# A change to a kernel

A Trainium2 kernel in raw Bass. Each change is traced through the code before it is run; then its result is given, and at the end why.

## The inputs

The reference program's inputs, by name, type and shape:

~~~text
L0_attn_u: float32 [2, 4096, 256]
L0_attn_pre_norm_w: float32 [256]
L0_attn_in_proj_w: float32 [768, 256]
L0_attn_short_w: float32 [768, 1, 3]
L0_attn_short_b: float32 [768]
L0_attn_log_poles: float32 [256, 16, 1]
L0_attn_residues: float32 [256, 16]
L0_attn_D_skip: float32 [256]
L0_attn_out_proj_w: float32 [256, 256]
L0_attn_post_norm_w: float32 [256]
L0_attn_l1_w: float32 [672, 256]
L0_attn_l2_w: float32 [672, 256]
L0_attn_l3_w: float32 [256, 672]
L0_ffn_W1: float32 [1024, 256]
L0_ffn_b1: float32 [1024]
L0_ffn_W2: float32 [256, 1024]
L0_ffn_b2: float32 [256]
L0_ffn_scale: float32 []
~~~

## The kernel

This version passes the check below. Parts that the changes do not touch are left out, as marked.

~~~python
from contextlib import ExitStack
import concourse.bass as bass
from concourse import mybir
ALU = mybir.AluOpType
ACT = mybir.ActivationFunctionType
F32 = mybir.dt.float32
F32R = mybir.dt.float32r
P = 128
B, L, D = 2, 4096, 256
TOKENS = B * L
KB = D // P
STATES = 16
TAPS = 3
ZB = 3 * D // P
CH = P
COLS = TOKENS // CH
BC = L // CH
FF = 672
FULL, REST = FF // P, FF % P
FB = FULL + 1
H = 1024
HB = H // P
EPS_LN, EPS_RMS = 1e-5, 1e-6
TA = 512
CA = TA // P
UA = TOKENS // TA
GC = P // STATES
GROUPS = D // GC
BCONSTS = 12
FIRST = GROUPS // 2
QUAD = 4
TOEPS_EARLY = 6
TC = 256
CC = TC // P
UC = TOKENS // TC
UCB = UC // B
LORA = 4
def valid(n, units):
    return 0 <= n < units
def wait(eng, sem, value):
    if value > 0:
        eng.wait_ge(sem, value)
def aggregate_after(dve, vector, mark, sem, value):
    dve.wait_ge(sem, value)
    vector.memset(mark, 0.0)
def toeplitz_rows(taps_dram, g):
    return bass.AP(taps_dram.tensor, 2 * CH * GC * g, [[1, P], [2 * CH, GC], [1, CH]])
def toep_early(v, g):
    home = (v["wl3"] + v["wl1"] + v["wl2"])[g]
    return home[:].rearrange("p m o -> p (m o)")[:, 0:GC * CH].rearrange("p (c t) -> p c t", t=CH).bitcast(F32)
def build(nc, x, pre_w, in_w, short_w, short_b, lp_chan, lp_group, lp_flat, res_chan, res_group,
          d_skip, out_w, post_w, l1_w, l2_w, l3_w, w1, b1, w2, b2, scale, out):
    x2_dram = nc.dram_tensor("x2_scratch", (P, KB, TOKENS), F32, kind="Internal").ap()
    taps_dram = nc.dram_tensor("taps_scratch", (D, 2 * CH), F32, kind="Internal").ap()
    toep_dram = nc.dram_tensor("toep_scratch", (GROUPS - TOEPS_EARLY, P, GC, CH), F32, kind="Internal").ap()
    lora_dram = nc.dram_tensor("lora_scratch", (4 * LORA, D), F32, kind="Internal").ap()
    with ExitStack() as whole:
        def sb(ctx, name, shape, dt=F32):
            return ctx.enter_context(nc.sbuf_tensor(name, shape, dt))
        def ps(ctx, name, shape):
            return ctx.enter_context(nc.psum_tensor(name, shape, F32))
        def sem(ctx, name):
            return ctx.enter_context(nc.semaphore(name))
        ident = sb(whole, "ident", [P, P])
        neg_half = sb(whole, "neg_half", [P, 2, CA])
        neg_one = sb(whole, "neg_one", [P, CC])
        norm_scale = sb(whole, "norm_scale", [P, 2, COLS])
        norm_shift = sb(whole, "norm_shift", [P, 2, COLS])
        x2s = sb(whole, "x2s", [P, KB, TC])
        x2_in = sem(whole, "x2_in")
        y_first = [sem(whole, f"y_first{i}") for i in range(3)]
        yin = sb(whole, "yin", [P, KB, TC])
        mark = sb(whole, "mark", [P, 1])
        seq = sb(whole, "seq", [P, P, KB, COLS])
        wout = [sb(whole, f"wout_{s}", [P, KB, D], F32R) for s in "hl"]
        wl1 = [sb(whole, f"wl1_{s}", [P, KB, FULL * P], F32R) for s in "hl"]
        wl2 = [sb(whole, f"wl2_{s}", [P, KB, FULL * P], F32R) for s in "hl"]
        wrest = [sb(whole, f"wrest_{s}", [P, KB, 2 * REST], F32R) for s in "hl"]
        wl3 = [sb(whole, f"wl3_{s}", [P, FULL, D], F32R) for s in "hl"]
        wstack = sb(whole, "wstack", [3 * REST, D], F32R)
        with ExitStack() as early:
            lpg = sb(early, "lpg", [P, GROUPS])
            rg = sb(early, "rg", [P, GROUPS])
            lpb_first = sb(early, "lpb_first", [P, FIRST * P])
            collect_first = sb(early, "collect_first", [P, QUAD * P])
            to_end = sb(early, "to_end", [P, 1])
            ahead = sb(early, "ahead", [P, CH])
            own = sb(early, "own", [P, 2, KB * B, BC])
            own_high = sb(early, "own_high", [P, 2, KB * B, BC])
            later = sb(early, "later", [P, 2, KB * B, BC])
            x2_out = [sem(early, f"x2_out{i}") for i in range(2)]
            poles_in = sem(early, "poles_in")
            bconst = sem(early, "bconst")
            collect_early = sem(early, "collect_early")
            toep_early_in = sem(early, "toep_early_in")
            toep_written = sem(early, "toep_written")
# ... lines 97 to 99 left out
def phase_a(nc, whole, sb, ps, sem, v):
# ... lines 101 to 103 left out
    POWERS = 16
    FIRST_POWERS, LAST_POWERS = 18, 3
    ROWS_HERE = 2
    OVER, SLOTS, XBUFS = TAPS - 1, 4, 3
    ORDER = (2, 4, 3, 5, 0, 1)
    NORMED = {2: (0,), 4: (1,), 5: (2, 3)}
    with ExitStack() as ctx:
# ... lines 111 to 126 left out
        both = sb(ctx, "both", [P, CA, 2])
# ... lines 128 to 133 left out
        zt = [sb(ctx, f"zt_{s}", [P, 2, KB, TA], F32R) for s in "hl"]
# ... lines 135 to 148 left out
        S = {n: sem(ctx, "a_" + n) for n in names.split()}
        CHAIN = 9
        x_rows = v["x"].rearrange("(n c p) d -> n p c d", c=CA, p=P)
        def sums(m, u):
            return x2c[:, u % 2, m] if m < KB else conv[:, m - KB]
        def sums_of(m, u, tap):
            at = TAPS - 1 - tap
            return sums(m, u)[:, at:at + TA]
        def slot(b):
            return ps_z[b % SLOTS]
        def opens(u):
            return u % (UA // B) == 0
        def steps():
            return range(-2, UA + 2)
        def powers_at(n, i=0):
            if n is None:
                return range(FIRST_POWERS)
            if not 0 <= n <= LAST_POWERS:
                return range(0)
            at = FIRST_POWERS + 2 * (2 * n + i // 3)
            return range(at, min(at + 2, KB * STATES))
        def matrices_at(u):
            steps_left, count = UA - LAST_POWERS - 3, GROUPS - TOEPS_EARLY
            i = u - LAST_POWERS - 3
            return range(TOEPS_EARLY + i * count // steps_left, TOEPS_EARLY + (i + 1) * count // steps_left)
        def rows_done(u):
            return CA * (u + 1) - ROWS_HERE
# ... lines 176 to 178 left out
            def load_rows(u):
                if u >= XBUFS:
                    sp.wait_ge(S["zn_done"], rows_done(u - XBUFS))
                    sp.wait_ge(S["zn_first"], ROWS_HERE)
                sp.dma_start(xa[:, u % XBUFS], x_rows[u]).then_inc(x_in[u % XBUFS], 16)
# ... lines 184 to 282 left out
            def carry(u, j):
                pool.wait_ge(S["xv_done"], KB * u + j + 1)
                pair = conv[:].rearrange("p (a k) t -> p k a t", k=KB)[:, j]
                over = pair[:, :, TA:]
                if opens(u + 1):
                    biases = sbias[:, KB:].rearrange("p (a k) -> p k a", k=KB)[:, j]
                    over = biases.unsqueeze(2).broadcast_to([P, KB, OVER])
                nc.gpsimd.tensor_copy(pair[:, :, 0:OVER], over).then_inc(S["carried"], 1)
            def carry_x2(u):
                pool.wait_ge(S["x2_done"], u + 1)
                pool.wait_ge(S["conv_done"], ZB * (u + 1))
                wait(pool, x2_out[1 - u % 2], 16 * ((u + 1) // 2))
                over = x2c[:, u % 2, :, TA:]
                if opens(u + 1):
                    over = sbias[:, 0:KB].unsqueeze(2).broadcast_to([P, KB, OVER])
                nc.gpsimd.tensor_copy(x2c[:, 1 - u % 2, :, 0:OVER], over).then_inc(S["x2_carried"], 1)
# ... lines 299 to 323 left out
            def powers(steps):
                for i in steps:
                    wait(act, S["tap_sum"], i - POWERS + 1)
                    s, kb = divmod(i, KB)
                    nc.scalar.activation(pole_pow[:, i % POWERS], back[:], ACT.Exp,
                                         scale=lpc[:, kb, s:s + 1]).then_inc(S["tap_exp"], 1)
            def norm_rows(u, chunks):
                act.wait_ge(x_in[u % XBUFS], 16 * (u // XBUFS + 1))
                act.wait_ge(S["root_done"], 2 * u + 1)
                wait(act, S["zt_done"], KB * (u - 1))
                for c in chunks:
                    col = u * CA + c
                    nc.scalar.activation(zn[:, u % 2, c], xa[:, u % XBUFS, c], ACT.Identity,
                                         scale=norm_scale[:, 1, col:col + 1],
                                         bias=norm_shift[:, 1, col:col + 1]).then_inc(S["zn_done"], 1)
            def turned_high(u, b):
                act.wait_ge(S["zt_done"], KB * u + b + 1)
                wait(act, S["z_mm"], ZB * (u - 1))
                nc.scalar.activation(zt[0][:, u % 2, b], ps_t[b][:], ACT.Copy).then_inc(S["zh_done"], 1)
# ... lines 343 to 358 left out
            def gate_rows(u, j):
                act.wait_ge(S["xt_done"], KB * u + j + 1)
                nc.scalar.activation(seq[:, :, j, u * CA:(u + 1) * CA],
                                     ps_x[j][:].rearrange("p c h -> p h c"), ACT.Copy).then_inc(S["xs_done"], 1)
# ... lines 363 to 394 left out
            def measure(u, c):
                if c == 0:
                    dve.wait_ge(x_in[u % XBUFS], 16 * (u // XBUFS + 1))
                    wait(dve, S["chain"], CHAIN * (u - 2) + 2)
                nc.vector.bn_stats(stats[:, u % 2, c], xa[:, u % XBUFS, c]).then_inc(S["bn_done"], 1)
            def long_taps(steps):
                dve.wait_ge(S["taps_ready"], 1)
                for i in steps:
                    s, kb = divmod(i, KB)
                    dve.wait_ge(S["tap_exp"], i + 1)
                    wait(dve, S["tap_sum"], i - KB + 1)
                    nc.vector.scalar_tensor_tensor(taps[:, kb, 0:CH], pole_pow[:, i % POWERS],
                                                   rc[:, kb, s:s + 1], taps[:, kb, 0:CH],
                                                   ALU.mult, ALU.add).then_inc(S["tap_sum"], 1)
            def skip_tap():
                dve.wait_ge(S["tap_sum"], KB * STATES)
                for k in range(KB):
                    nc.vector.tensor_tensor(taps[:, k, CH - 1:CH], taps[:, k, CH - 1:CH],
                                            dsk[:, k:k + 1], ALU.add).then_inc(S["taps_ready"], 1)
            def turned_low(u, b):
                dve.wait_ge(S["zh_done"], KB * u + b + 1)
                high = zt[0][:, u % 2, b]
                nc.vector.tensor_tensor(zt[1][:, u % 2, b], ps_t[b][:], high.bitcast(F32), ALU.subtract
                                        ).then_inc(S["zl_done"], 1)
            def add_tap(u, i, tap, done):
                m, b = ORDER[i], ZB * u + i
                nc.vector.scalar_tensor_tensor(sums_of(m, u, tap), slot(b)[:], sw[:, m, tap:tap + 1],
                                               sums_of(m, u, tap), ALU.mult, ALU.add).then_inc(S[done], 1)
            def norm_here(c):
                nc.vector.tensor_scalar(zn[:, 0, c], xa[:, 0, c], norm_scale[:, 1, c:c + 1],
                                        norm_shift[:, 1, c:c + 1], ALU.mult, ALU.add).then_inc(S["zn_first"], 1)
# ... lines 426 to 470 left out
            def turn_rows(u, b):
                pe.wait_ge(S["zn_done"], rows_done(u))
                pe.wait_ge(S["zn_first"], ROWS_HERE)
                if u > 0:
                    pe.wait_ge(S["zl_done"], KB * (u - 1) + b + 1)
                for c in range(CA):
                    mm = nc.tensor.transpose(ps_t[b][:, c * P:(c + 1) * P], zn[:, u % 2, c, b * P:(b + 1) * P], ident[:])
                mm.then_inc(S["zt_done"], 1)
            def turn_gated(u, j):
                pe.wait_ge(S["xv_done"], KB * u + j + 1)
                wait(pe, S["xs_done"], KB * (u - 1) + j + 1)
                for c in range(CA):
                    mm = nc.tensor.transpose(ps_x[j][:, c], xv[:, j, c * P:(c + 1) * P], ident[:])
                mm.then_inc(S["xt_done"], 1)
# ... lines 485 to 497 left out
            def keep_running(dst, count):
                for _ in range(count):
                    nc.tensor.transpose(dst, ident[:], ident[:])
# ... lines 501 to 535 left out
def phase_b(nc, sb, ps, sem, v):
# ... lines 537 to 539 left out
    TOEPS, HALF = 8, P // 2
    PAIRS = GC // KB
    SIDES, TURNS = 2, GROUPS // 2
    SEAM = TURNS - 2
    QUADS, DEPTH, Y_BANKS = GROUPS // QUAD, 2 * QUAD, 3
    with ExitStack() as ctx:
# ... lines 546 to 553 left out
        raw = sb(ctx, "raw", [P, 2, KB, FF])
# ... lines 555 to 574 left out
        def gather_first(eng, k, c, pairs, done):
            row = k * COLS + c
            eng.dma_start(v["yin"][pairs, k, c * CH:(c + 1) * CH],
                          seq[row:row + 1, pairs].rearrange("p i k c -> p i (k c)")).then_inc(done, 16)
        def taken(n):
            return seq[:, n * SIDES * PAIRS:(n + 1) * SIDES * PAIRS].rearrange(
                "p (h r a) k c -> p r h (a k c)", h=SIDES, r=2)
# ... lines 582 to 584 left out
            def load(g):
                k = g - TOEPS_EARLY
                if k >= TOEPS:
                    sp.wait_ge(toep_mm, g - TOEPS + 1)
                sp.dma_start(toep[:, k % TOEPS], v["toep_dram"][k]).then_inc(toep_in[k % TOEPS], 16)
# ... lines 590 to 607 left out
        def _(pool):
            wout, wl3, wrest, wstack = v["wout"], v["wl3"], v["wrest"], v["wstack"]
            def flat(i):
                return raw[:, i].rearrange("p k f -> p (k f)")
            def load(k, dst, src):
                pool.dma_start(dst, src).then_inc(raw_in[k % 2], 16)
            def load_l(k, w):
                load(k, raw[:, k % 2], w.rearrange("(k p) f -> p k f", p=P))
            raw_out = raw[:, 0, :, 0:D]
            raw_l3 = flat(1)[:, 0:FULL * D].rearrange("p (m o) -> p m o", o=D)
            raw_stack = raw[0:3 * REST, 0, 0, 0:D]
            pool.dma_start(post[:], v["post_w"]).then_inc(post_in, 16)
            for i in range(2):
                pool.wait_ge(toep_in[i], 16)
            load_l(0, v["l2_w"])
            load_l(1, v["l1_w"])
            pool.wait_ge(post_in, 16)
            count = 0
            for k, (dst, at) in enumerate(((v["wl2"], 0), (v["wl1"], REST))):
                pool.wait_ge(raw_in[k], 16)
                for kk in range(KB):
                    nc.gpsimd.tensor_scalar(raw[:, k, kk], raw[:, k, kk], post[:, kk:kk + 1], 1.0,
                                            ALU.mult, ALU.mult).then_inc(split, 1)
                count += KB
                pool.wait_ge(split, count)
                pool.wait_ge(toep_mm, TOEPS_EARLY)
                parts = ((raw[:, k, :, 0:FULL * P], [w[:] for w in dst]),
                         (raw[:, k, :, FULL * P:], [w[:, :, at:at + REST] for w in wrest]))
                for piece, (high, low) in parts:
                    nc.gpsimd.tensor_copy(high, piece).then_inc(split, 1)
                    count += 1
                    pool.wait_ge(split, count)
                    nc.gpsimd.tensor_tensor(low, piece, high.bitcast(F32), ALU.subtract
                                            ).then_inc(split, 1)
                    count += 1
                pool.wait_ge(split, count)
                if k == 0:
                    load(0, raw_out, v["out_w"].rearrange("(k p) o -> p k o", p=P))
                else:
                    load(1, raw_l3, v["l3_w"][0:FULL * P].rearrange("(m p) o -> p m o", p=P))
            for k, (stage, high, low) in enumerate(((raw_out, wout[0][:], wout[1][:]),
                                                    (raw_l3, wl3[0][:], wl3[1][:]))):
                pool.wait_ge(raw_in[k], 32)
                nc.gpsimd.tensor_copy(high, stage).then_inc(split, 1)
                count += 1
                pool.wait_ge(split, count)
# ... lines 654 to 673 left out
        def _(act):
            act.wait_ge(poles_in, 48)
            act.wait_ge(bconst, BCONSTS)
            def gather(q):
                wait(act, s_mm, q - 1)
                first = q * QUAD
                if first < FIRST:
                    poles = lpb_first[:, first * P:(first + QUAD) * P]
                else:
                    act.wait_ge(poles_more, 16)
                    poles = lpb[:, (first - FIRST) * P:(first - FIRST + QUAD) * P]
                nc.scalar.activation(collect[:, q % 2], poles, ACT.Exp, scale=to_end[:, 0:1]
                                     ).then_inc(collect_done, 1)
            def decays(q):
                for g in range(q * QUAD, (q + 1) * QUAD):
                    wait(act, scan_done, g - DEPTH + 1)
                    nc.scalar.activation(decay[:, g % DEPTH], later[:].rearrange("p a c j -> p (a c j)"),
                                         ACT.Copy, scale=pole_chunk[:, g:g + 1]).then_inc(decay_done, 1)
            def spreads(q):
                wait(act, y_mm, QUAD // SIDES * (q - 1))
                for g in range(q * QUAD, (q + 1) * QUAD):
                    nc.scalar.activation(spread[:, g % DEPTH], ahead[:], ACT.Exp, scale=lpg[:, g:g + 1]
                                         ).then_inc(spread_done, 1)
            def take(n):
                act.wait_ge(y_mm, n + 1)
                if n < SEAM:
                    nc.scalar.activation(taken(n), ps_y[n % Y_BANKS][:], ACT.Copy).then_inc(y_done, 1)
                else:
                    nc.scalar.activation(taken(n)[:, 0], ps_y[n % Y_BANKS][:, 0], ACT.Copy).then_inc(y_done, 1)
            nc.scalar.activation(pole_chunk[:], lpg[:], ACT.Exp, scale=float(CH)).then_inc(pole_done, 1)
            act.wait_ge(pole_done, 1)
# ... lines 705 to 722 left out
        def _(dve):
# ... lines 724 to 727 left out
            for g in range(GROUPS):
# ... lines 729 to 738 left out
                nc.vector.tensor_tensor_scan(state[:, at].rearrange("p a c -> p (a c)"), decay[:, at],
                                             inflow[:, at].rearrange("p a c -> p (a c)"), 0.0,
                                             ALU.mult, ALU.add).then_inc(scan_done, 1)
            for n in range(SEAM, TURNS):
                dve.wait_ge(y_mm, n + 1)
                nc.vector.tensor_copy(taken(n)[:, 1], ps_y[n % Y_BANKS][:, 1]).then_inc(y_last, 1)
        @block.tensor
        def _(pe):
# ... lines 747 to 761 left out
            def out_of(g, j):
                return ps_y[g // SIDES % Y_BANKS][:, j // 2, g % SIDES, (j % 2) * P:(j % 2 + 1) * P]
            def inside(n):
                wait(pe, y_done, n - Y_BANKS + 1)
                for g in range(n * SIDES, (n + 1) * SIDES):
# ... lines 767 to 772 left out
                    for j in range(PAIRS):
                        for i in range(KB):
                            mm = nc.tensor.matmul(out_of(g, j)[i * HALF:(i + 1) * HALF],
                                                  seq[:, g * PAIRS + j, i], matrix[:, KB * j + i],
                                                  start=(g % SIDES == 0 and j % 2 == 0), stop=False,
                                                  skip_group_check=True)
                    mm.then_inc(toep_mm, 1)
            def from_states(n):
                pe.wait_ge(spread_done, (n + 1) * SIDES)
                pe.wait_ge(scan_done, (n + 1) * SIDES)
                for g in range(n * SIDES, (n + 1) * SIDES):
                    at = g % DEPTH
                    for a in range(2):
                        for r in range(2):
                            rows = slice(r * HALF, (r + 1) * HALF)
                            mm = nc.tensor.matmul(out_of(g, 2 * r + a), state[rows, at, a], spread[rows, at],
                                                  start=False, stop=(a == 1 and g % SIDES == SIDES - 1),
                                                  skip_group_check=True)
                mm.then_inc(y_mm, 1)
            states_of(0)
            for q in range(QUADS):
# ... lines 794 to 803 left out
def phase_c(nc, sb, ps, sem, v):
# ... lines 805 to 807 left out
    wrest, wstack = v["wrest"], v["wstack"]
    x2_dram, lora_dram, yin = v["x2_dram"], v["lora_dram"], v["yin"]
    FFN_AT, OUT_AT, KEPT = 2, 3, 3
    LAST, HIGHS_FIRST = UC - 1, 6
    PASSES = ((0, 0), (0, 1), (1, 0))
    PASSES_T = ((0, 0), (1, 0), (0, 1))
    ACT_HIGHS = FB - 2
    RING = 4
    FIRST_OUT = (14, 5, 3)
    BEFORE_TURN = {0: (8, 7, 8, 6), 2: (0, 0, 0, 6), 3: (0, 5, 0, 4), 19: (0, 5, 5, 5)}
    BEFORE_HIGH = {0: 9, 1: 10, 2: 10, 3: 9, 19: 9}
    BEFORE_LOW = {1: 13, 2: 7, 3: 13, 19: 10}
    BEFORE_DOWN = {0: (6, 6), 1: (4, 4)}
    HIDS = 3
    with ExitStack() as ctx:
# ... lines 823 to 835 left out
        yt = [sb(ctx, f"yt_{s}", [P, KB, TC], F32R) for s in "hl"]
        yrow = sb(ctx, "yrow", [P, 2, CC, D])
        rows = sb(ctx, "rows", [P, CC, D])
        zt = [sb(ctx, f"mt_{s}", [P, KB, TC], F32R) for s in "hl"]
        xt = [sb(ctx, f"xt_{s}", [P, KB, TC], F32R) for s in "hl"]
        gate = sb(ctx, "gate", [P, 2, TC])
        prod = sb(ctx, "prod", [P, 2, TC])
        pt = [sb(ctx, f"pt_{s}", [P, FULL, TC], F32R) for s in "hl"]
# ... lines 844 to 846 left out
        ht = [sb(ctx, f"ht_{s}", [P, HB, TC], F32R) for s in "hl"]
        even = sb(ctx, "even", [P, LORA, D])
        frow = sb(ctx, "frow", [P, CC, D])
        odd = sb(ctx, "odd", [P, KB, 2 * LORA])
        bn = sb(ctx, "bn", [P, 3, CC, 6])
        mva = sb(ctx, "mva", [P, CC, 2])
        mvx = sb(ctx, "mvx", [P, CC, 2])
        mvf = sb(ctx, "mvf", [P, CC, 2])
        sc = sb(ctx, "sc", [P, 4, CC])
        mean_a = sb(ctx, "mean_a", [P, KEPT, CC])
        shift = sb(ctx, "shift", [P, 3, CC])
        sums = sb(ctx, "sums", [P, CC])
        mark_act = sb(ctx, "mark_act", [P, 1])
        ps_t = ps(ctx, "ps_rt", [P, KB, TC])
        ps_o = ps(ctx, "ps_o", [P, CC, D])
        ps_m = ps(ctx, "ps_m", [P, CC, D])
        ps_w = ps(ctx, "ps_w", [P, CC, D])
        ring = [ps(ctx, f"ps_ring{i}", [P, 2, TC]) for i in range(RING)]
        names = """xa_in xb_in rows_out consts_in base2_in y_in yf_done yh_done yl_done o_mm
                   xhat_done yrow_done
                   squared rms_arg rms_done zm_done zt_mm zh_done zl_done ml_mm gate_done prod_done
                   ph_done high_here pl_done stacked m_mm a_done a_stat a_var a_scale a_mean x1_done x_stat x_var
                   x_scale xn_done xt_mm xh_done xl_done h_mm hid_done hh_even hh_odd hl_done w2_mm f_done
                   f_stat f_var f_scale f_shift f_norm f_bare x_bare out_done lora_out even_in odd_done weight_add
                   weight_high weight_low1 weight_low2"""
        S = {n: sem(ctx, "c_" + n) for n in names.split()}
        S["x2_in"] = v["x2_in"]
        base1_in = [sem(ctx, f"c_base1_in{q}") for q in range(LORA)]
        x_rows = v["x"].rearrange("(n c p) d -> n p c d", c=CC, p=P)
        out_rows = v["out"].rearrange("(n c p) d -> n p c d", c=CC, p=P)
        PIECES = LORA + KB
        ADDS = 2 * LORA * KB
        def piece(i):
            if i < LORA:
                span = slice(i * D, (i + 1) * D)
                return base1[:, :, span], we1[0][:, :, span], we1[1][:, :, span]
            return [w.rearrange("p (r j) o -> p j r o", j=KB)[:, i - LORA]
                    for w in (base2[:], we2[0][:], we2[1][:])]
        def product_views(m):
            if m < FULL:
                return pt[0][:, m], prod[:, m % 2], pt[1][:, m]
            return pstack[0:REST], prod[0:REST, m % 2], pstack[2 * REST:]
        def steps():
            return range(-1, UC + OUT_AT)
        def batch_of_rows(n):
            return (n - 1) // UCB if valid(n - 1, UC) and (n - 1) % UCB == 0 else None
        def batch_of_weights(n):
            return batch_of_rows(n - 1)
        def late(w):
            return valid(w, UC) and w % UCB == 0
        block = ctx.enter_context(nc.Block())
        @block.sync
        def _(sp):
            def load_base1(made):
                for q in range(LORA):
                    span = slice(q * D, (q + 1) * D)
                    wait(sp, S["h_mm"], HB * (UCB * made - 1) + (q + 1) * D // P)
                    sp.dma_start(base1[:, :, span], v["w1"].rearrange("(k p) h -> p k h", p=P)[:, :, span]
                                 ).then_inc(base1_in[q], 16)
            def load_base2(made):
                wait(sp, S["w2_mm"], UCB * made)
                sp.dma_start(base2[:], v["w2"].rearrange("(m p) o -> p m o", p=P)).then_inc(S["base2_in"], 16)
            def load_even(bank):
                sp.dma_start(even[:], bass.AP(lora_dram.tensor, 2 * bank * D, [[0, P], [2 * D, LORA], [1, D]])
                             ).then_inc(S["even_in"], 16)
            def load_y(n):
                for k in range(KB):
                    for c in range(CC):
                        row = k * COLS + n * CC + c
                        sp.dma_start(yin[:, k, c * CH:(c + 1) * CH],
                                     seq[row:row + 1].rearrange("p i k c -> p i (k c)")).then_inc(S["y_in"], 16)
            sp.dma_start(xa[:], x_rows[0]).then_inc(S["xa_in"], 16)
            for n in steps():
# ... lines 920 to 947 left out
                if n == -1:
# ... lines 949 to 951 left out
                    sp.dma_start(b1s[:], v["b1"]).then_inc(S["consts_in"], 16)
                    sp.dma_start(b2s[:], bass.AP(v["b2"].tensor, 0, [[0, P], [1, D]])).then_inc(S["consts_in"], 16)
                    sp.dma_start(scale_s[:], bass.AP(v["scale"].tensor, 0, [[0, P], [1, 1]])
                                 ).then_inc(S["consts_in"], 16)
# ... lines 956 to 963 left out
            def inverse_root(var, to, done, n):
                pool.wait_ge(S[var], n + 1)
                nc.gpsimd.tensor_tensor(sc[:, to], sc[:, to], neg_half[:, 0, 0:CC], ALU.pow
                                        ).then_inc(S[done], 1)
# ... lines 968 to 997 left out
        def _(act):
            def high_parts(made, pieces):
                for i in pieces:
                    adds = KB * (i + 1) if i < LORA else LORA * (KB + i - LORA + 1)
                    act.wait_ge(S["weight_add"], ADDS * made + adds)
                    src, high, low = piece(i)
                    nc.scalar.activation(high, src, ACT.Copy).then_inc(S["weight_high"], 1)
            def load_table(function):
                nc.scalar.activation(mark_act[:], neg_half[:, 0, 0:1], function)
            def first_norm(n):
                act.wait_ge(S["xa_in"], 16 * (n + 1))
                for c in range(CC):
                    col = n * CC + c
                    nc.scalar.activation(xa[:, c], xa[:, c], ACT.Identity, scale=ln_scale[:, col:col + 1],
                                         bias=ln_shift[:, col:col + 1]).then_inc(S["xhat_done"], 1)
            def product_high(n, m):
                act.wait_ge(S["prod_done"], FB * n + m + 1)
                if m == 0:
                    wait(act, S["m_mm"], n)
                high, src = product_views(m)[:2]
                nc.scalar.activation(high, src, ACT.Copy).then_inc(S["ph_done"], 1)
            def mlp_gate(n, m):
                act.wait_ge(S["ml_mm"], FB * n + m + 1)
                wait(act, S["prod_done"], FB * n + m - 1)
                rows_of = slice(0, P) if m < FULL else slice(REST, 2 * REST)
                nc.scalar.activation(gate[rows_of, m % 2], ring[m % RING][rows_of, 0],
                                     ACT.Gelu_apprx_tanh).then_inc(S["gate_done"], 1)
            def last_norm(w, c):
                act.wait_ge(S["f_shift"], 3 * (w + 1))
                act.wait_ge(S["f_stat"], 2 * CC * (w + 1))
                nc.scalar.activation(frow[:, c], frow[:, c], ACT.Identity, scale=sc[:, 2, c:c + 1],
                                     bias=shift[:, 2, c:c + 1]).then_inc(S["f_norm"], 1)
            def hidden(h):
                if h == 0:
                    act.wait_ge(S["consts_in"], 16 * 3)
                wait(act, S["w2_mm"], h)
                for m in range(HB):
                    b = HB * h + m
                    act.wait_ge(S["h_mm"], b + 1)
                    block_of = ring[(m + 2) % RING][:, 0]
                    if m % 2 == 0 and m > 0:
                        nc.scalar.activation(ht[0][:, m], block_of, ACT.Gelu, bias=b1s[:, m:m + 1]
                                             ).then_inc(S["hh_even"], 1)
                    wait(act, S["hl_done"], b - HIDS + 1)
                    nc.scalar.activation(hid[:, m % HIDS], block_of, ACT.Gelu,
                                         bias=b1s[:, m:m + 1]).then_inc(S["hid_done"], 1)
                    if m == 1:
                        act.wait_ge(S["hid_done"], b)
                        nc.scalar.activation(ht[0][:, 0], hid[:, 0], ACT.Copy).then_inc(S["hh_even"], 1)
            for n in steps():
                u, h, w = n - 1, n - FFN_AT, n - OUT_AT
# ... lines 1049 to 1068 left out
                if valid(u, UC):
                    act.wait_ge(S["xt_mm"], u + 1)
                    wait(act, S["h_mm"], HB * u)
                    nc.scalar.activation(xt[0][:], ps_t[:], ACT.Copy).then_inc(S["xh_done"], 1)
                if valid(n + 1, UC):
                    act.wait_ge(S["yrow_done"], n + 2)
                    wait(act, S["rms_arg"], n + 1)
                    wait(act, S["xt_mm"], n)
                    if made is not None:
                        act.wait_ge(S["lora_out"], 16 * (made + 1))
                    for c in range(CC):
                        nc.scalar.activation(rows[:, c], yrow[:, (n + 1) % 2, c], ACT.Square,
                                             accum_out=sums[:, c:c + 1]).then_inc(S["squared"], 1)
                    act.wait_ge(S["rms_done"], n + 2)
                    for c in range(CC):
                        nc.scalar.activation(rows[:, c], yrow[:, (n + 1) % 2, c], ACT.Copy,
                                             scale=sc[:, 3, c:c + 1]).then_inc(S["zm_done"], 1)
                    if valid(h, UC):
                        load_table(ACT.Gelu_apprx_tanh)
                    act.wait_ge(S["zt_mm"], n + 2)
                    wait(act, S["ml_mm"], FB * (n + 1))
                    nc.scalar.activation(zt[0][:], ps_t[:], ACT.Copy).then_inc(S["zh_done"], 1)
                    if not valid(n, UC):
                        load_table(ACT.Gelu_apprx_tanh)
# ... lines 1093 to 1098 left out
        def _(dve):
            def measure(src, kind, stat):
                for c in range(CC):
                    nc.vector.bn_stats(bn[:, kind, c], src[:, c]).then_inc(S[stat], 1)
            def aggregate(kind, mv, stat, var, n):
                aggregate_after(dve, nc.vector, mark[:], S[stat], 2 * CC * n + CC)
                for c in range(CC):
                    nc.vector.bn_aggr(mv[:, c], bn[:, kind, c]).then_inc(S[stat], 1)
                dve.wait_ge(S[stat], 2 * CC * (n + 1))
                nc.vector.tensor_scalar(sc[:, kind], mv[:, :, 1], EPS_LN, None, ALU.add
                                        ).then_inc(S[var], 1)
            def split_low(low, src, high, done):
                nc.vector.tensor_tensor(low, src, high.bitcast(F32), ALU.subtract).then_inc(S[done], 1)
# ... lines 1112 to 1119 left out
                    dve.wait_ge(S["x2_in"], 16 * (n + 1))
                    back = yin[:].rearrange("p b (c t) -> p (b c) t", t=CH)[:, :, ::-1]
                    ordered = x2s[:].rearrange("p b (c t) -> p (b c) t", t=CH)
                    nc.vector.tensor_tensor(ordered, back, ordered, ALU.mult).then_inc(S["yf_done"], 1)
                elif part == 1:
                    dve.wait_ge(S["yf_done"], n + 1)
                    wait(dve, S["o_mm"], n)
                    nc.vector.tensor_copy(yt[0][:], x2s[:]).then_inc(S["yh_done"], 1)
                else:
                    dve.wait_ge(S["yh_done"], n + 1)
                    split_low(yt[1][:], x2s[:], yt[0][:], "yl_done")
            def mlp_product(n, m):
                b = FB * n + m
                dve.wait_ge(S["gate_done"], b + 1)
                wait(dve, S["pl_done"], b - 1)
                if m < FULL:
                    value, gated = ring[m % RING][:, 1], gate[:, m % 2]
                else:
                    value, gated = ring[m % RING][0:REST, 0], gate[REST:2 * REST, m % 2]
                nc.vector.tensor_tensor(product_views(m)[1], value, gated, ALU.mult
                                        ).then_inc(S["prod_done"], 1)
                if m > 0:
                    product_low(n, m - 1)
                if m == FB - 1:
                    product_low(n, m)
            def product_low(n, m):
                high, src, low = product_views(m)
                if m < ACT_HIGHS:
                    dve.wait_ge(S["ph_done"], ACT_HIGHS * n + m + 1)
                else:
                    dve.wait_ge(S["prod_done"], FB * n + m + 1)
                    nc.vector.tensor_copy(high, src).then_inc(S["high_here"], 1)
                    dve.wait_ge(S["high_here"], (FB - ACT_HIGHS) * n + m - ACT_HIGHS + 1)
                if m == FULL:
                    nc.vector.tensor_copy(pstack[REST:2 * REST], src).then_inc(S["stacked"], 1)
                split_low(low, src, high, "pl_done")
            def second_rows(u):
                dve.wait_ge(S["x_scale"], u + 1)
                wait(dve, S["zt_mm"], min(u + 2, UC))
                wait(dve, S["xt_mm"], u)
                for c in range(CC):
                    nc.vector.tensor_scalar(rows[:, c], x1[:, u % KEPT, c], mvx[:, c, 0:1],
                                            sc[:, 1, c:c + 1], ALU.subtract, ALU.mult
                                            ).then_inc(S["xn_done"], 1)
            def hidden_low(h, m):
                b = HB * h + m
                if m % 2:
                    dve.wait_ge(S["hid_done"], b + 1)
                    if m == 1:
                        wait(dve, S["w2_mm"], h)
                    nc.vector.tensor_copy(ht[0][:, m], hid[:, m % HIDS]).then_inc(S["hh_odd"], 1)
                    dve.wait_ge(S["hh_odd"], HB // 2 * h + m // 2 + 1)
                else:
                    dve.wait_ge(S["hh_even"], HB // 2 * h + m // 2 + 1)
                    dve.wait_ge(S["hid_done"], b + 1)
                split_low(ht[1][:, m], hid[:, m % HIDS], ht[0][:, m], "hl_done")
            def scaled_odd(made):
                dve.wait_ge(S["xl_done"], UCB * made + 1)
                dve.wait_ge(S["consts_in"], 16 * 3)
                cols = [t[:, :, 2:2 + 4 * LORA:2].bitcast(F32) for t in xt]
                nc.vector.tensor_tensor(odd[:], cols[0], cols[1], ALU.add).then_inc(S["odd_done"], 1)
                dve.wait_ge(S["odd_done"], 2 * made + 1)
                nc.vector.tensor_scalar(odd[:], odd[:], scale_s[:, 0:1], None, ALU.mult
                                        ).then_inc(S["odd_done"], 1)
            def add_rank_one(weights, row, col):
                nc.vector.scalar_tensor_tensor(weights, row, col, weights, ALU.mult, ALU.add
                                               ).then_inc(S["weight_add"], 1)
            def up_weights(made, q):
                dve.wait_ge(S["odd_done"], 2 * made + 2)
                dve.wait_ge(S["even_in"], 32 * made + 16)
                dve.wait_ge(base1_in[q], 16 * (made + 1))
                for kb in range(KB):
                    add_rank_one(base1[:, kb, q * D:(q + 1) * D], even[:, q], odd[:, kb, q:q + 1])
            def down_weights(made, i):
                dve.wait_ge(S["even_in"], 32 * made + 32)
                dve.wait_ge(S["base2_in"], 16 * (made + 1))
                span = D // LORA
                for q in range(LORA):
                    add_rank_one(piece(i)[0][:, :, q * span:(q + 1) * span],
                                 even[:, q].rearrange("p (a r) -> p r a", r=LORA),
                                 odd[:, i - LORA, LORA + q:LORA + q + 1])
            def low_part(made, i, done):
                dve.wait_ge(S["weight_high"], PIECES * made + i + 1)
                src, high, low = piece(i)
                split_low(low, src, high, done)
            def last_sum(w):
                if w == 0:
                    dve.wait_ge(S["consts_in"], 16 * 3)
                dve.wait_ge(S["w2_mm"], w + 1)
                wait(dve, S["rows_out"], 16 * w)
                nc.vector.tensor_tensor(frow[:], ps_w[:], b2s[:].unsqueeze(1).broadcast_to([P, CC, D]),
                                        ALU.add).then_inc(S["f_done"], 1)
                dve.wait_ge(S["f_done"], w + 1)
                measure(frow[:], 2, "f_stat")
            def last_variance(w):
                wait(dve, S["f_norm"], CC * w)
                aggregate(2, mvf, "f_stat", "f_var", w)
            def last_chunks(w):
# ... lines 1218 to 1222 left out
                for c, bank in enumerate((ps_w, ps_m)):
                    dve.wait_ge(S["w2_mm"], w + c + 1)
                    nc.vector.tensor_tensor(xa[:, c], bank[:, c], b2s[:], ALU.add).then_inc(S["f_done"], 1)
                    dve.wait_ge(S["f_done"], w + c + 1)
                    nc.vector.bn_stats(bn[:, 2, c], xa[:, c]).then_inc(S["f_stat"], 1)
# ... lines 1228 to 1238 left out
                    nc.vector.scalar_tensor_tensor(xa[:, c], xa[:, c], sc[:, 2, c:c + 1], kept[:, c],
                                                   ALU.mult, ALU.add).then_inc(S["out_done"], 1)
            def output(w):
                dve.wait_ge(S["f_norm"], CC * (w + 1))
                nc.vector.tensor_tensor(frow[:], frow[:], x1[:, w % KEPT], ALU.add
                                        ).then_inc(S["out_done"], 1)
            for n in steps():
# ... lines 1246 to 1295 left out
                if valid(n + 1, UC):
                    dve.wait_ge(S["xhat_done"], CC * (n + 2))
                    dve.wait_ge(S["o_mm"], n + 2)
                    nc.vector.tensor_tensor(yrow[:, (n + 1) % 2], ps_o[:], xa[:], ALU.add
                                            ).then_inc(S["yrow_done"], 1)
                    dve.wait_ge(S["squared"], CC * (n + 2))
                    wait(dve, S["zm_done"], CC * (n + 1))
                    nc.vector.tensor_scalar(sc[:, 3], sums[:], 1.0 / D, EPS_RMS, ALU.mult, ALU.add
                                            ).then_inc(S["rms_arg"], 1)
                if made is not None:
                    for q in range(LORA // 2):
# ... lines 1307 to 1309 left out
                if valid(n, UC):
                    acc = yrow[:, n % 2]
                    dve.wait_ge(S["m_mm"], n + 1)
                    dve.wait_ge(S["zm_done"], CC * (n + 1))
                    nc.vector.tensor_tensor(acc, ps_m[:], acc, ALU.add).then_inc(S["a_done"], 1)
                    dve.wait_ge(S["a_done"], n + 1)
                    measure(acc, 0, "a_stat")
# ... lines 1317 to 1320 left out
                    for c in range(CC):
                        nc.vector.scalar_tensor_tensor(x1[:, n % KEPT, c], acc[:, c], sc[:, 0, c:c + 1],
                                                       xb[:, c], ALU.mult, ALU.add).then_inc(S["x1_done"], 1)
                if valid(n + 1, UC):
                    dve.wait_ge(S["zh_done"], n + 2)
                    split_low(zt[1][:], ps_t[:], zt[0][:], "zl_done")
                if made is not None:
# ... lines 1328 to 1339 left out
        def _(pe):
            def product(out, lhs, rhs, blocks, closed=True, passes=PASSES, low_ready=None,
                        filler=0, highs_ready=()):
                todo = [(a, b, kk) for a, b in passes for kk in range(blocks)]
                for j, (a, b, kk) in enumerate(todo):
                    if low_ready and j == len(todo) - blocks:
                        keep_running(filler)
                        pe.wait_ge(*low_ready)
                    if j == HIGHS_FIRST:
                        for there in highs_ready:
                            pe.wait_ge(*there)
                    mm = nc.tensor.matmul(out, lhs(a, kk), rhs(b, kk), start=(j == 0),
                                          stop=(closed and j == len(todo) - 1))
                return mm
            def chunk(c):
                return slice(c * P, (c + 1) * P)
            def keep_running(count):
                for _ in range(count):
                    nc.tensor.matmul(ps_w[:, 0], wout[0][:, 0, 0:P], wout[0][:, 0], start=True, stop=True)
            def transpose_unit(dst, src):
                for b in range(KB):
                    for c in range(CC):
                        mm = nc.tensor.transpose(dst[:, b, chunk(c)], src[:, c, b * P:(b + 1) * P], ident[:])
                return mm
            def mlp_block(n, m):
                if m >= RING:
                    pe.wait_ge(S["prod_done"], FB * n + m - RING + 1)
                else:
                    wait(pe, S["hid_done"], HB * (n - FFN_AT) - (1 if m == 0 else 0))
                if m == 0:
                    keep_running(BEFORE_HIGH.get(n, 0))
                    pe.wait_ge(S["zh_done"], n + 1)
                bank = ring[m % RING]
                if m < FULL:
                    for side, w in enumerate((wl1, wl2)):
                        mm = product(bank[:, side], lambda a, kk: w[a][:, kk, m * P:(m + 1) * P],
                                     lambda b, kk: zt[b][:, kk], KB, passes=PASSES_T,
                                     low_ready=(S["zl_done"], n + 1) if m == side == 0 else None,
                                     filler=BEFORE_LOW.get(n, 0))
                else:
                    mm = product(bank[0:2 * REST, 0], lambda a, kk: wrest[a][:, kk],
                                 lambda b, kk: zt[b][:, kk], KB)
                mm.then_inc(S["ml_mm"], 1)
            def out_projection(n):
                if n == 0:
                    keep_running(FIRST_OUT[0])
                    pe.wait_ge(v["y_first"][1], 16 * KB * CC)
                    keep_running(FIRST_OUT[1])
                    pe.wait_ge(S["yf_done"], 1)
                    keep_running(FIRST_OUT[2])
                    pe.wait_ge(S["yh_done"], 1)
                else:
                    pe.wait_ge(S["yl_done"], n + 1)
                wait(pe, S["yrow_done"], n)
                for c in range(CC):
                    mm = product(ps_o[:, c], lambda a, kk: yt[a][:, kk, chunk(c)],
                                 lambda b, kk: wout[b][:, kk], KB,
                                 low_ready=(S["yl_done"], n + 1) if n == c == 0 else None)
                mm.then_inc(S["o_mm"], 1)
            def mlp_down(n):
                if n in BEFORE_DOWN:
                    keep_running(BEFORE_DOWN[n][0])
                    pe.wait_ge(S["pl_done"], FB * n + FB - 1)
                    keep_running(BEFORE_DOWN[n][1])
                pe.wait_ge(S["pl_done"], FB * (n + 1))
                pe.wait_ge(S["stacked"], n + 1)
                wait(pe, S["a_done"], n)
                for c in range(CC):
                    product(ps_m[:, c], lambda a, m: pt[a][:, m, chunk(c)],
                            lambda b, m: wl3[b][:, m], FULL, closed=False)
                    mm = nc.tensor.matmul(ps_m[:, c], pstack[:, chunk(c)], wstack[:],
                                          start=False, stop=True)
                mm.then_inc(S["m_mm"], 1)
            def ffn_up(h, n, first):
                pe.wait_ge(S["xl_done"], h + 1)
                for m in range(HB):
                    if m >= RING:
                        pe.wait_ge(S["hid_done"], HB * h + m - RING + 1)
                    elif valid(n, UC):
                        pe.wait_ge(S["prod_done"], FB * n + FB - RING + m + 1)
                    else:
                        wait(pe, S["hid_done"], HB * h)
                    if first is not None:
                        pe.wait_ge(S["weight_low1"], LORA * first + m * P // D + 1)
                    product(ring[(m + 2) % RING][:, 0], lambda a, kk: we1[a][:, kk, m * P:(m + 1) * P],
                            lambda b, kk: xt[b][:, kk], KB).then_inc(S["h_mm"], 1)
            def ffn_down(h, c):
                bank = ps_m if (h, c) == (LAST, CC - 1) else ps_w
# ... lines 1428 to 1439 left out
                if c == CC - 1 or h == LAST:
                    mm.then_inc(S["w2_mm"], 1)
            def turn_scaled(n):
                if n in BEFORE_TURN:
# ... lines 1444 to 1446 left out
                    keep_running(counts[1])
                    pe.wait_ge(S["squared"], CC * (n + 1))
                    keep_running(counts[2])
                    pe.wait_ge(S["rms_done"], n + 1)
                    keep_running(counts[3])
                pe.wait_ge(S["zm_done"], CC * (n + 1))
                if n > 1:
                    pe.wait_ge(S["xl_done"], n - 1)
                wait(pe, S["zl_done"], n)
                transpose_unit(ps_t, rows).then_inc(S["zt_mm"], 1)
            def turn_second(u):
                pe.wait_ge(S["xn_done"], CC * (u + 1))
                pe.wait_ge(S["zl_done"], min(u + 2, UC))
                wait(pe, S["xl_done"], u)
                transpose_unit(ps_t, rows).then_inc(S["xt_mm"], 1)
# ... lines 1462 to 1488 left out
    def get(name):
        return np.asarray(inputs["L0_" + name])
    def by_partition(a, p=P):
        a = a.reshape((a.shape[0] // p, p) + a.shape[1:])
        return np.ascontiguousarray(np.moveaxis(a, 0, 1))
# ... lines 1494 to 1520 left out
def kernel(**inputs):
    import numpy as np
    import concourse.bacc as bacc
    from concourse.bass_utils import run_bass_kernel_spmd
    nc = bacc.Bacc("TRN2", target_bir_lowering=False, num_devices=1)
    laid = arrays(inputs)
    args = [nc.dram_tensor(f"in_{name}", a.shape, mybir.dt.from_np(a.dtype), kind="ExternalInput").ap()
            for name, a in laid.items()]
    out = nc.dram_tensor("out", (TOKENS, D), F32, kind="ExternalOutput").ap()
    build(nc, *args, out)
    ran = run_bass_kernel_spmd(nc, [{f"in_{name}": a for name, a in laid.items()}], core_ids=[0])
    return np.asarray(ran.results[0]["out"]).reshape(B, L, D)
~~~

## The check

Each version is built for the chip and then run in the instruction-level simulator with its race detector on. The run must end, and the outputs must be finite and agree with the reference within bounds. A version can fail by a data race, a semaphore race, a deadlock, NaN or inf, wrong values, a read of memory that it has not written, or a refusal by the build. The simulator fills memory that was never written with NaN and refuses most reads of bytes that still belong to an earlier tile.

## Change 1, to the kernel above

~~~diff
--- before.py
+++ after.py
@@ -75,7 +75,7 @@
         wout = [sb(whole, f"wout_{s}", [P, KB, D], F32R) for s in "hl"]
         wl1 = [sb(whole, f"wl1_{s}", [P, KB, FULL * P], F32R) for s in "hl"]
         wl2 = [sb(whole, f"wl2_{s}", [P, KB, FULL * P], F32R) for s in "hl"]
-        wrest = [sb(whole, f"wrest_{s}", [P, KB, 2 * REST], F32R) for s in "hl"]
+        wrest = sb(whole, "wrest", [P, KB, 4 * REST], F32R)
         wl3 = [sb(whole, f"wl3_{s}", [P, FULL, D], F32R) for s in "hl"]
         wstack = sb(whole, "wstack", [3 * REST, D], F32R)
         with ExitStack() as early:
@@ -632,7 +632,7 @@
                 pool.wait_ge(split, count)
                 pool.wait_ge(toep_mm, TOEPS_EARLY)
                 parts = ((raw[:, k, :, 0:FULL * P], [w[:] for w in dst]),
-                         (raw[:, k, :, FULL * P:], [w[:, :, at:at + REST] for w in wrest]))
+                         (raw[:, k, :, FULL * P:], [wrest[:, :, i:i + REST] for i in (at, 2 * REST + at)]))
                 for piece, (high, low) in parts:
                     nc.gpsimd.tensor_copy(high, piece).then_inc(split, 1)
                     count += 1
@@ -864,7 +864,7 @@
         ring = [ps(ctx, f"ps_ring{i}", [P, 2, TC]) for i in range(RING)]
         names = """xa_in xb_in rows_out consts_in base2_in y_in yf_done yh_done yl_done o_mm
                    xhat_done yrow_done
-                   squared rms_arg rms_done zm_done zt_mm zh_done zl_done ml_mm gate_done prod_done
+                   squared rms_arg rms_done zm_done zt_mm zh_done zl_done ml_mm rest_low rest_done gate_done prod_done
                    ph_done high_here pl_done stacked m_mm a_done a_stat a_var a_scale a_mean x1_done x_stat x_var
                    x_scale xn_done xt_mm xh_done xl_done h_mm hid_done hh_even hh_odd hl_done w2_mm f_done
                    f_stat f_var f_scale f_shift f_norm f_bare x_bare out_done lora_out even_in odd_done weight_add
@@ -1019,9 +1019,12 @@
             def mlp_gate(n, m):
                 act.wait_ge(S["ml_mm"], FB * n + m + 1)
                 wait(act, S["prod_done"], FB * n + m - 1)
-                rows_of = slice(0, P) if m < FULL else slice(REST, 2 * REST)
-                nc.scalar.activation(gate[rows_of, m % 2], ring[m % RING][rows_of, 0],
-                                     ACT.Gelu_apprx_tanh).then_inc(S["gate_done"], 1)
+                opened, source = gate[:, m % 2], ring[m % RING][:, 0]
+                if m == FULL:
+                    nc.scalar.activation(opened[2 * REST:], source[2 * REST:], ACT.Copy).then_inc(S["rest_low"], 1)
+                    act.wait_ge(S["rest_done"], n + 1)
+                    opened = source = opened[REST:2 * REST]
+                nc.scalar.activation(opened, source, ACT.Gelu_apprx_tanh).then_inc(S["gate_done"], 1)
             def last_norm(w, c):
                 act.wait_ge(S["f_shift"], 3 * (w + 1))
                 act.wait_ge(S["f_stat"], 2 * CC * (w + 1))
@@ -1135,13 +1138,21 @@
                 if m < FULL:
                     value, gated = ring[m % RING][:, 1], gate[:, m % 2]
                 else:
-                    value, gated = ring[m % RING][0:REST, 0], gate[REST:2 * REST, m % 2]
+                    value, gated = gate[0:REST, m % 2], gate[REST:2 * REST, m % 2]
                 nc.vector.tensor_tensor(product_views(m)[1], value, gated, ALU.mult
                                         ).then_inc(S["prod_done"], 1)
-                if m > 0:
+                if 0 < m < FB - 1:
                     product_low(n, m - 1)
+                if m == FULL - 1:
+                    rest_sum(n)
+                    product_low(n, m)
                 if m == FB - 1:
                     product_low(n, m)
+            def rest_sum(n):
+                pair = gate[:, FULL % 2]
+                dve.wait_ge(S["rest_low"], n + 1)
+                nc.vector.tensor_tensor(pair[0:2 * REST], ring[FULL % RING][0:2 * REST, 0], pair[2 * REST:], ALU.add
+                                        ).then_inc(S["rest_done"], 1)
             def product_low(n, m):
                 high, src, low = product_views(m)
                 if m < ACT_HIGHS:
@@ -1377,8 +1388,11 @@
                                      low_ready=(S["zl_done"], n + 1) if m == side == 0 else None,
                                      filler=BEFORE_LOW.get(n, 0))
                 else:
-                    mm = product(bank[0:2 * REST, 0], lambda a, kk: wrest[a][:, kk],
-                                 lambda b, kk: zt[b][:, kk], KB)
+                    for b, columns in enumerate((4 * REST, 2 * REST)):
+                        for kk in range(KB):
+                            mm = nc.tensor.matmul(bank[0:columns, 0], wrest[:, kk, 0:columns], zt[b][:, kk],
+                                                  start=(b == kk == 0), stop=(b == kk == 1),
+                                                  skip_group_check=True)
                 mm.then_inc(S["ml_mm"], 1)
             def out_projection(n):
                 if n == 0:
~~~

### Trace

1. The hunks in diff order.
 - Allocation: `wrest` goes from two `[P, KB, 2*REST]` tensors to one `[P, KB, 4*REST]`. FF = 672 gives FULL = 5, REST = 32, FB = 6, so 4*REST = 128.
 - Phase B split: destination slices of `wrest` for the high and low parts.
 - Names: new semaphores `rest_low` and `rest_done`.
 - `mlp_gate`: at m = 5 an ACT copy of PSUM rows 64:128 into `gate[64:128, 1]`, a wait on `rest_done`, then Gelu in place on `gate[32:64, 1]`.
 - `mlp_product`: value read from `gate[0:32, 1]`; `product_low` is reordered; new `rest_sum` adds `ring[1][0:64, 0]` and `gate[64:128, 1]` into `gate[0:64, 1]`.
 - PE `mlp_block`, m = 5: four matmuls into `ring[1]`, 128 columns twice, then 64 columns twice.

2. Space. The old pair is 2 x 2 x 64 x 4 = 1024 bytes per partition; the new tensor is 2 x 128 x 4 = 1024. There is no growth. Two semaphores are added; the total of the kernel's semaphores cannot be formed from the printed lines, but phase C's list is 64 names against the 256 on the core, of which some are reserved.

3. Phase B slices. k = 0 has `at` = 0 (wl2) and k = 1 has `at` = REST = 32 (wl1). The list gives high `[at:at+32]` and low `[64+at:64+at+32]`. Columns are therefore wl2 high 0:32, wl1 high 32:64, wl2 low 64:96, wl1 low 96:128: all 128 written. Is `wrest` a local there? `wout, wl3, wrest, wstack = v["wout"], ...` binds it, and inside a list comprehension in the function body the name resolves as a closure. `i` is the comprehension's own variable. `at` is evaluated only in the outermost iterable, so it is fine. Shapes: `piece` is [P, KB, 32], the same as the destination. `high.bitcast(F32)` on a sliced AP was applied to a slice before as well. The wait on `split` between copy and subtract remains.
 Is `wrest` used elsewhere as a list? Phase C binds `wrest = v["wrest"]`, and the only printed use there is the changed product. If `v` is filled from locals, the same key carries the tensor; that line is left out, and a tensor is passed for other keys such as `wstack`.

4. Matmul arithmetic. Old PASSES are (0,0), (0,1), (1,0): Wh·zh, Wh·zl, Wl·zh. New: with b = 0, columns 0:128 give Wh·zh in rows 0:64 and Wl·zh in rows 64:128; with b = 1, columns 0:64 add Wh·zl to rows 0:64. Rows 0:64 plus rows 64:128 give the old sum, row for row: 0:32 with 64:96 (wl2), 32:64 with 96:128 (wl1). The value rows 0:32 and gate rows 32:64 match the old layout.
 Flags: `start` at b == kk == 0 covers all 128 partitions, so the bits of all four quadrants are cleared and then set over columns 0:256. kk = 1 accumulates on 128 rows. b = 1 accumulates on 0:64. `stop` is b == kk == 1, which evaluates as b == kk and kk == 1, so only the last. Rows 64:128 never see a stop; `skip_group_check=True` is given, as in phase B where groups are interleaved. The Trainium skill states that last_mm has no observable effect on hardware.
 Operands: the lhsT slice is [128, 64 or 128] F32R, the moving operand [128, 256] F32R. Output partition 0. Legal.

5. Is zl ready at m = 5? `low_ready` for `zl_done` is waited on at m = 0, earlier on the same PE queue. It remains.

6. PE bank reuse. `ring[1]` at m = 5 was last used by m = 1. The wait is `prod_done >= 6n + 5 - 4 + 1 = 6n + 2`, products 0 and 1 done, so both `ring[1]` sides have been read: side 0 by the Gelu of m = 1 (before that product), side 1 by the product. Closed.

7. ACT at m = 5. `ml_mm >= 6n + 6`, `prod_done >= 6n + 4`. The slot `gate[:, 1]` was last read by product 3, the fourth product, so `prod_done >= 6n + 4` covers the WAR for the copy to `gate[64:128, 1]`. Gelu(3) wrote `gate[:, 1]` on the same queue; product 3 waited on its completion, so the WAW is ordered too. The copy reads PSUM partitions 64:128, start 64 with 64 partitions, legal.

8. DVE `rest_sum`. It waits `rest_low >= n + 1`, which orders PE's matmuls (via ACT's `ml_mm` wait) and ACT's copy before the add. It writes `gate[0:64, 1]`; the last reader is product 3, on DVE itself. ACT's copy waited `prod_done >= 6n + 4`, so completion of product 3 is transitively known. One PSUM input, the other SBUF; two inputs at start partitions 0 and 64 but in different memories, so the two-SBUF-inputs rule is not met. Does the bank conflict on `ring[1]`? ACT's read of rows 64:128 has finished before `rest_low`. PE's next block writes other banks until the next unit or `ffn_up`.

9. Product at m = 5: value `gate[0:32, 1]` and gated `gate[32:64, 1]`. Both inputs are SBUF tensors, starting in partition 0 and 32. The output is `prod[0:32, 1]`. The old value lay in PSUM at `ring[..][0:REST, 0]`, so only one SBUF input existed. Does a rule refuse that? The Trainium skill's Vector page says the compiler back end compares the start partitions of the SBUF inputs of `tensor_tensor` and refuses with NCC_IBIR297 when they differ. Here they are 0 and 32, for certain, on the first unit. "Each version is built for the chip", so that check is in the path if the build runs the back end's verifier. The same page describes the hang hazard of such an instruction, with a later one reading the same quadrant through the second interface.
 Do existing two-SBUF-input instructions obey equality? `split_low` for the rest: `low` is `pstack[64:]`, an output; the inputs `prod[0:32]` and `pstack[0:32]` both start at 0. That layout keeps the inputs aligned and moves only the output. Old m = 5 used PSUM plus SBUF at 32. No printed passing line has two SBUF inputs with different starts.

10. Deadlock order. DVE at m = 4: product(4), `product_low(3)`, `rest_sum`, `product_low(4)`. `rest_sum` waits on `rest_low`, which follows PE block 5 (needs `prod_done` 6n + 2, met) and ACT at m = 5. ACT before that may issue `product_high(n, m)` for m < 4, which needs `prod_done` up to 6n + 4, met. ACT's Gelu then waits `rest_done`, given by `rest_sum`, then product 5. `product_low(3)` needs `ph_done` 4n + 4, issued by ACT for m = 3; whether it precedes `mlp_gate(n, 5)` or follows lies in left-out lines. If it followed, `rest_low` would still be issued only after `prod_done >= 6n + 4`, and ACT would hold at `rest_done` while DVE held at `product_low(3)`. In the old order `product_low(3)` stood after product 4, before product 5; `product_high(n, 3)` after gate 5 was then allowed. This cannot be settled from the printed lines.

11. Other sums. `product_low` order becomes 0, 1, 2, 3, 4, 5: at m = 4 both 3 and 4, at m = 5 only 5. `pl_done` per unit is still six. The wait `pl_done >= b - 1` at m = 5 is covered. `high_here` for m = 4, 5 counts 2n + 1, 2n + 2, unchanged. `prod_done` for m = 4 is awaited before its high copy.

12. Gelu in place on `gate[32:64, 1]`: `rest_done >= n + 1` orders the sum before. DVE's product 5 waits `gate_done >= 6n + 6`; ACT's Gelu followed `rest_done`, so `gate[0:32, 1]` is also complete. Data ordering closes. Next unit's gate(1) waits `prod_done >= 6(n+1)`, so the WAR on `gate[:, 1]` is closed as well.

13. Weighing. Arithmetic, PSUM bits, handshakes and counts close; the ACT placement of `product_high(n, 3)` stays unseen. The certain finding is step 9: a VectorE `tensor_tensor` with SBUF inputs at partitions 0 and 32, refused by the back end regardless of schedule. The forecast is a refusal by the build, met before any simulated hang.

Verdict before the run: the build refuses it (chance of passing: 10 in 100).

### Result

The version passed the check. It also gave the right result on a Trainium2 chip.

## Why change 1 passed

A near version was refused by the build:

~~~text
AssertionError: tensor_tensor: in0 and in1 cannot both be in PSUM; an instruction reads at most one non-scalar input from PSUM (copy one to SBUF first)
  line 1101, in phase_c: @block.vector
  line 1291, in _: mlp_product(n, 4)
  line 1147, in mlp_product: rest_sum(n)
  line 1155, in rest_sum: nc.vector.tensor_tensor(gate[0:2 * REST, m % 2], bank[0:2 * REST, 0], bank[2 * REST:, 0], ALU.add
~~~

From that version to this one:

~~~diff
--- before.py
+++ after.py
@@ -865,5 +865,5 @@
         names = """xa_in xb_in rows_out consts_in base2_in y_in yf_done yh_done yl_done o_mm
                    xhat_done yrow_done
-                   squared rms_arg rms_done zm_done zt_mm zh_done zl_done ml_mm rest_done gate_done prod_done
+                   squared rms_arg rms_done zm_done zt_mm zh_done zl_done ml_mm rest_low rest_done gate_done prod_done
                    ph_done high_here pl_done stacked m_mm a_done a_stat a_var a_scale a_mean x1_done x_stat x_var
                    x_scale xn_done xt_mm xh_done xl_done h_mm hid_done hh_even hh_odd hl_done w2_mm f_done
@@ -1018,11 +1018,11 @@
                 nc.scalar.activation(high, src, ACT.Copy).then_inc(S["ph_done"], 1)
             def mlp_gate(n, m):
-                if m < FULL:
-                    act.wait_ge(S["ml_mm"], FB * n + m + 1)
-                    wait(act, S["prod_done"], FB * n + m - 1)
-                    opened, source = gate[:, m % 2], ring[m % RING][:, 0]
-                else:
+                act.wait_ge(S["ml_mm"], FB * n + m + 1)
+                wait(act, S["prod_done"], FB * n + m - 1)
+                opened, source = gate[:, m % 2], ring[m % RING][:, 0]
+                if m == FULL:
+                    nc.scalar.activation(opened[2 * REST:], source[2 * REST:], ACT.Copy).then_inc(S["rest_low"], 1)
                     act.wait_ge(S["rest_done"], n + 1)
-                    opened = source = gate[REST:2 * REST, m % 2]
+                    opened = source = opened[REST:2 * REST]
                 nc.scalar.activation(opened, source, ACT.Gelu_apprx_tanh).then_inc(S["gate_done"], 1)
             def last_norm(w, c):
@@ -1150,8 +1150,7 @@
                     product_low(n, m)
             def rest_sum(n):
-                m, bank = FULL, ring[FULL % RING]
-                dve.wait_ge(S["ml_mm"], FB * n + m + 1)
-                dve.wait_ge(S["prod_done"], FB * n + m - 1)
-                nc.vector.tensor_tensor(gate[0:2 * REST, m % 2], bank[0:2 * REST, 0], bank[2 * REST:, 0], ALU.add
+                pair = gate[:, FULL % 2]
+                dve.wait_ge(S["rest_low"], n + 1)
+                nc.vector.tensor_tensor(pair[0:2 * REST], ring[FULL % RING][0:2 * REST, 0], pair[2 * REST:], ALU.add
                                         ).then_inc(S["rest_done"], 1)
             def product_low(n, m):
~~~

The summed rest block could most easily have broken on its operands. The four matmuls leave the main products in rows 0:64 of `ring[1]` and the low-weight terms in rows 64:128, and VectorE must add them. The near version gave `tensor_tensor` both halves from PSUM, and the builder's message states the deciding rule: at most one non-scalar PSUM input. The Trainium skill's PSUM page agrees: a second PSUM input reads as zeros.

Here `nc.scalar.activation(opened[2 * REST:], source[2 * REST:], ACT.Copy)` moves rows 64:128 to SBUF, `dve.wait_ge(S["rest_low"], n + 1)` orders the add, and its second input is `pair[2 * REST:]`.

The other risk is the product at m = 5, with SBUF inputs in quadrants 0 and 1. Under the skill's Vector page it could hang only with a later VectorE instruction that has no wait on it. The next is `product_low(n, 5)`, which opens with `dve.wait_ge(S["prod_done"], FB * n + m + 1)`, that is 6n + 6, the product's own increment. That page also says the compiler back end refuses unequal starts (NCC_IBIR297). The build and the chip accepted them, so on the refusal the page and the result disagree for this build.

The trace in hindsight. Step 9 went wrong. It took "the compiler back end compares the start partitions" as a check this build must run, although it wrote "if the build runs the back end's verifier", and step 13 then called the refusal "certain". It named the hang hazard and left it untested. The printed `dve.wait_ge(S["prod_done"], FB * n + m + 1)`, reached because m = 5 is not below ACT_HIGHS = 4, is a wait on that very product, so the pair is not exposed.

Step 8 had already closed the near version's fault with "One PSUM input, the other SBUF". The possible cycle in step 10 is not in the passing version: the run ended. The counts 6n + 2, 6n + 4 and 6n + 6 recount correctly.

To carry over. When a change gives a VectorE `tensor_tensor` inputs from new places, check that at most one is in PSUM; if two SBUF inputs start in different quadrants, find the wait on that instruction before the next VectorE one, and do not count a compiler back end refusal as certain without evidence that the build applies it.
